# Re-pipelining of the single-pass graph attention (`attend_once`): new stage order and look-ahead on the SP, DVE, ACT and PE queues

A Trainium2 kernel in raw Bass, reviewed for correctness before it was run.

## The reference

~~~python
import numpy as np
import jax
import jax.numpy as jnp
def _softmax(x, axis=-1):
    return jax.nn.softmax(x, axis=axis)
def _gelu(x):
    return jax.nn.gelu(x, approximate=True)
def _silu(x):
    return jax.nn.silu(x)
def _sigmoid(x):
    return jax.nn.sigmoid(x)
def _layernorm(x, axis=-1, eps=1e-05):
    m = jnp.mean(x, axis=axis, keepdims=True)
    v = jnp.var(x, axis=axis, keepdims=True)
    return (x - m) / jnp.sqrt(v + eps)
def _scatter_add(tgt, idx, src, axis=0):
    return tgt.at[idx].add(src)
def _segment_sum(src, seg, n):
    return jax.ops.segment_sum(src, seg, n)
kernel_name = 'mk_gnn_resnorm_d4_gnn_r8_f93c7e'
def setup_inputs(seed: int=0):
    np.random.seed(seed)
    _w = jnp.asarray
    def _rec_inputs():
        import jax
        import jax.numpy as jnp
        _gk = jax.random.key(seed)
        x = -0.000202 + 1 * jax.random.normal(jax.random.fold_in(_gk, 1), (6250, 128), jnp.float32)
        _s = jax.random.randint(jax.random.fold_in(_gk, 2), (50000,), 0, 6250, jnp.int32)
        _d = jax.random.randint(jax.random.fold_in(_gk, 3), (50000,), 0, 6250, jnp.int32)
        _loop = jnp.arange(6250, dtype=jnp.int32)
        src = jnp.concatenate([_s, _d, _loop])
        dst = jnp.concatenate([_d, _s, _loop])
        _o = jnp.argsort(dst, stable=True)
        src = src[_o]
        dst = dst[_o]
        edge_type_40 = jax.random.randint(jax.random.fold_in(_gk, 14), (106250,), 0, 40, jnp.int32)
        return (x, src, dst, edge_type_40)
    x, src, dst, edge_type_40 = _rec_inputs()
    def _L0_gnn_setup():
        import jax, jax.numpy as jnp
        import numpy as np
        N, E, D, R = (6250, 200000, 128, 40)
        DIFFUSION_STEPS = 1
        key = jax.random.key(seed)
        ks = jax.random.split(key, 8)
        return {'h': jax.random.normal(ks[0], (N, D), dtype=jnp.float32), 'rFeatures': jax.random.normal(ks[1], (R, D), dtype=jnp.float32), 'relation_weights': jax.random.normal(ks[2], (R, D, D), dtype=jnp.float32) * (1.0 / np.sqrt(D)), 'loop_weight': jax.random.normal(ks[3], (D, D), dtype=jnp.float32) * (1.0 / np.sqrt(D)), 'norm': jax.random.uniform(ks[4], (N, 1), dtype=jnp.float32), 'edge_src': jax.random.randint(ks[5], (E,), 0, N, dtype=jnp.int32), 'edge_dst': jax.random.randint(ks[6], (E,), 0, N, dtype=jnp.int32), 'edge_type': jax.random.randint(ks[7], (E,), 0, R, dtype=jnp.int32)}
    _L0_gnn_all = _L0_gnn_setup()
    _L0_gnn_in = {k: v for k, v in _L0_gnn_all.items() if k in ('rFeatures', 'relation_weights', 'loop_weight')}
    del _L0_gnn_all
    def _L1_gnn_setup():
        import jax, jax.numpy as jnp
        import numpy as np
        N, E = (6250, 100000)
        IN_DIM, HID, HEADS, OUT_DIM = (128, 64, 4, 128)
        NEG_SLOPE = 0.2
        def _gat_forward(x, edge_index, W, att_src, att_dst, bias, fc_w, fc_b):
            n = x.shape[0]
            h = (x @ W).reshape(n, HEADS, HID)
            loops = jnp.arange(n, dtype=edge_index.dtype)
            src = jnp.concatenate([edge_index[0], loops])
            dst = jnp.concatenate([edge_index[1], loops])
            a_src = jnp.einsum('nhf,hf->nh', h, att_src)
            a_dst = jnp.einsum('nhf,hf->nh', h, att_dst)
            e = jax.nn.leaky_relu(a_src[src] + a_dst[dst], NEG_SLOPE)
            m = jax.ops.segment_max(e, dst, num_segments=n)
            ex = jnp.exp(e - m[dst])
            denom = jax.ops.segment_sum(ex, dst, num_segments=n)
            alpha = ex / denom[dst]
            msg = h[src] * alpha[:, :, None]
            agg = jax.ops.segment_sum(msg, dst, num_segments=n)
            out = agg.reshape(n, HEADS * HID) + bias
            out = jax.nn.relu(out)
            return out @ fc_w + fc_b
        key = jax.random.key(seed)
        ks = jax.random.split(key, 8)
        s = 1.0 / np.sqrt(IN_DIM)
        x = jax.random.normal(ks[0], (N, IN_DIM), dtype=jnp.float32)
        edge_index = jax.random.randint(ks[1], (2, E), 0, N, dtype=jnp.int64)
        W = jax.random.uniform(ks[2], (IN_DIM, HEADS * HID), jnp.float32, -s, s)
        att_src = jax.random.uniform(ks[3], (HEADS, HID), jnp.float32, -s, s)
        att_dst = jax.random.uniform(ks[4], (HEADS, HID), jnp.float32, -s, s)
        bias = jnp.zeros((HEADS * HID,), jnp.float32)
        sf = 1.0 / np.sqrt(HEADS * HID)
        fc_w = jax.random.uniform(ks[5], (HEADS * HID, OUT_DIM), jnp.float32, -sf, sf)
        fc_b = jax.random.uniform(ks[6], (OUT_DIM,), jnp.float32, -sf, sf)
        return {'x': x, 'edge_index': edge_index, 'W': W, 'att_src': att_src, 'att_dst': att_dst, 'bias': bias, 'fc_w': fc_w, 'fc_b': fc_b}
    _L1_gnn_all = _L1_gnn_setup()
    _L1_gnn_in = {k: v for k, v in _L1_gnn_all.items() if k in ('W', 'att_src', 'att_dst', 'bias', 'fc_w', 'fc_b')}
    del _L1_gnn_all
    def _L2_gnn_setup():
        import jax, jax.numpy as jnp
        import numpy as np
        N_NODES = 6250
        N_EDGES = 100000
        F_IN = 128
        N_HEADS = 4
        F_OUT = 32
        key = jax.random.key(seed)
        ks = jax.random.split(key, 6)
        x = jax.random.normal(ks[0], (N_NODES, F_IN), dtype=jnp.float32)
        edge_index = jax.random.randint(ks[1], (2, N_EDGES), 0, N_NODES, dtype=jnp.int64)
        lim = float(np.sqrt(6.0 / (F_IN + N_HEADS * F_OUT)))
        W_proj = jax.random.uniform(ks[2], (F_IN, N_HEADS * F_OUT), jnp.float32, -lim, lim)
        W_skip = jax.random.uniform(ks[3], (F_IN, N_HEADS * F_OUT), jnp.float32, -lim, lim)
        score_src = jax.random.normal(ks[4], (1, N_HEADS, F_OUT), dtype=jnp.float32) * 0.1
        score_tgt = jax.random.normal(ks[5], (1, N_HEADS, F_OUT), dtype=jnp.float32) * 0.1
        bias = jnp.zeros((N_HEADS * F_OUT,), dtype=jnp.float32)
        return {'x': x, 'edge_index': edge_index, 'W_proj': W_proj, 'score_src': score_src, 'score_tgt': score_tgt, 'W_skip': W_skip, 'bias': bias}
    _L2_gnn_all = _L2_gnn_setup()
    _L2_gnn_in = {k: v for k, v in _L2_gnn_all.items() if k in ('W_proj', 'score_src', 'score_tgt', 'W_skip', 'bias')}
    del _L2_gnn_all
    def _L3_gnn_setup():
        import jax, jax.numpy as jnp
        import numpy as np
        K = 8
        NITER = 6
        TAU = 1.0
        EPS = 1e-12
        N_NODES = 6250
        D = 128
        N_EDGES = 62500
        def _factor_normalize(v):
            nrm = jnp.linalg.norm(v, axis=-1, keepdims=True)
            return v / jnp.maximum(nrm, EPS)
        key = jax.random.key(seed)
        kx, ke = jax.random.split(key)
        x = jax.random.normal(kx, (N_NODES, D), dtype=jnp.float32)
        edge_index = jax.random.randint(ke, (2, N_EDGES), 0, N_NODES, dtype=jnp.int64)
        return {'x': x, 'edge_index': edge_index}
    _L3_gnn_all = _L3_gnn_setup()
    _L3_gnn_in = {k: v for k, v in _L3_gnn_all.items() if k in ()}
    del _L3_gnn_all
    return {'x': x, 'src': src, 'dst': dst, 'edge_type_40': edge_type_40, 'L0_gnn_rFeatures': _L0_gnn_in['rFeatures'], 'L0_gnn_relation_weights': _L0_gnn_in['relation_weights'], 'L0_gnn_loop_weight': _L0_gnn_in['loop_weight'], 'L1_gnn_W': _L1_gnn_in['W'], 'L1_gnn_att_src': _L1_gnn_in['att_src'], 'L1_gnn_att_dst': _L1_gnn_in['att_dst'], 'L1_gnn_bias': _L1_gnn_in['bias'], 'L1_gnn_fc_w': _L1_gnn_in['fc_w'], 'L1_gnn_fc_b': _L1_gnn_in['fc_b'], 'L2_gnn_W_proj': _L2_gnn_in['W_proj'], 'L2_gnn_score_src': _L2_gnn_in['score_src'], 'L2_gnn_score_tgt': _L2_gnn_in['score_tgt'], 'L2_gnn_W_skip': _L2_gnn_in['W_skip'], 'L2_gnn_bias': _L2_gnn_in['bias']}
def reference(x, src, dst, edge_type_40, L0_gnn_rFeatures, L0_gnn_relation_weights, L0_gnn_loop_weight, L1_gnn_W, L1_gnn_att_src, L1_gnn_att_dst, L1_gnn_bias, L1_gnn_fc_w, L1_gnn_fc_b, L2_gnn_W_proj, L2_gnn_score_src, L2_gnn_score_tgt, L2_gnn_W_skip, L2_gnn_bias):
    import jax
    import jax.numpy as jnp
    def _L0_gnn_ref(h, rFeatures, relation_weights, loop_weight, norm, edge_src, edge_dst, edge_type):
        import jax, jax.numpy as jnp
        import numpy as np
        N, E, D, R = (6250, 200000, 128, 40)
        DIFFUSION_STEPS = 1
        n, d = h.shape
        r = relation_weights.shape[0]
        seg = edge_dst.astype(jnp.int32) * r + edge_type.astype(jnp.int32)
        for _ in range(DIFFUSION_STEPS):
            S = jax.ops.segment_sum(h[edge_src], seg, num_segments=n * r).reshape(n, r, d)
            cnt = jax.ops.segment_sum(jnp.ones(edge_src.shape, h.dtype), seg, num_segments=n * r).reshape(n, r)
            agg = jnp.einsum('nrd,rdf->nf', S, relation_weights) + cnt @ rFeatures
            h = agg * norm
        h = jax.nn.relu(h + h @ loop_weight)
        return h
    def _L1_gnn_ref(x, edge_index, W, att_src, att_dst, bias, fc_w, fc_b):
        import jax, jax.numpy as jnp
        import numpy as np
        N, E = (6250, 100000)
        IN_DIM, HID, HEADS, OUT_DIM = (128, 64, 4, 128)
        NEG_SLOPE = 0.2
        def _gat_forward(x, edge_index, W, att_src, att_dst, bias, fc_w, fc_b):
            n = x.shape[0]
            h = (x @ W).reshape(n, HEADS, HID)
            loops = jnp.arange(n, dtype=edge_index.dtype)
            src = jnp.concatenate([edge_index[0], loops])
            dst = jnp.concatenate([edge_index[1], loops])
            a_src = jnp.einsum('nhf,hf->nh', h, att_src)
            a_dst = jnp.einsum('nhf,hf->nh', h, att_dst)
            e = jax.nn.leaky_relu(a_src[src] + a_dst[dst], NEG_SLOPE)
            m = jax.ops.segment_max(e, dst, num_segments=n)
            ex = jnp.exp(e - m[dst])
            denom = jax.ops.segment_sum(ex, dst, num_segments=n)
            alpha = ex / denom[dst]
            msg = h[src] * alpha[:, :, None]
            agg = jax.ops.segment_sum(msg, dst, num_segments=n)
            out = agg.reshape(n, HEADS * HID) + bias
            out = jax.nn.relu(out)
            return out @ fc_w + fc_b
        return _gat_forward(x, edge_index, W, att_src, att_dst, bias, fc_w, fc_b)
    def _L2_gnn_ref(x, edge_index, W_proj, score_src, score_tgt, W_skip, bias):
        import jax, jax.numpy as jnp
        import numpy as np
        N_NODES = 6250
        N_EDGES = 100000
        F_IN = 128
        N_HEADS = 4
        F_OUT = 32
        N = x.shape[0]
        H, F = (score_src.shape[1], score_src.shape[2])
        src, tgt = (edge_index[0], edge_index[1])
        proj = (x @ W_proj).reshape(N, H, F)
        s_src = jnp.sum(proj * score_src, axis=-1)
        s_tgt = jnp.sum(proj * score_tgt, axis=-1)
        scores = jax.nn.leaky_relu(s_src[src] + s_tgt[tgt], negative_slope=0.2)
        exp_scores = jnp.exp(scores - jnp.max(scores))
        denom = jax.ops.segment_sum(exp_scores, tgt, num_segments=N)
        att = exp_scores / (denom[tgt] + 1e-16)
        weighted = proj[src] * att[:, :, None]
        out = jax.ops.segment_sum(weighted, tgt, num_segments=N)
        if out.shape[-1] == x.shape[-1]:
            out = out + x[:, None, :]
        else:
            out = out + (x @ W_skip).reshape(N, H, F)
        out = out.reshape(N, H * F) + bias
        return jax.nn.elu(out)
    def _L3_gnn_ref(x, edge_index):
        import jax, jax.numpy as jnp
        import numpy as np
        K = 8
        NITER = 6
        TAU = 1.0
        EPS = 1e-12
        N_NODES = 6250
        D = 128
        N_EDGES = 62500
        def _factor_normalize(v):
            nrm = jnp.linalg.norm(v, axis=-1, keepdims=True)
            return v / jnp.maximum(nrm, EPS)
        n, d = x.shape
        k, dd = (K, d // K)
        src, trg = (edge_index[0], edge_index[1])
        xk = _factor_normalize(x.reshape(n, k, dd))
        z = xk[src]
        u = xk
        for _ in range(NITER):
            p = jax.nn.softmax(jnp.sum(z * u[trg], axis=2) / TAU, axis=1)
            msg = (z * p[:, :, None]).reshape(-1, d)
            agg = jax.ops.segment_sum(msg, trg, num_segments=n)
            u = _factor_normalize(agg.reshape(n, k, dd) + xk)
        return u.reshape(n, d)
    edge_index = jnp.stack([src, dst])
    deg = jnp.maximum(jax.ops.segment_sum(jnp.ones(dst.shape, jnp.float32), dst, num_segments=6250), 1.0)
    deg_isqrt = deg ** (-0.5)
    x = _layernorm(x + _L0_gnn_ref(x, L0_gnn_rFeatures, L0_gnn_relation_weights, L0_gnn_loop_weight, deg_isqrt[:, None], src, dst, edge_type_40), axis=-1)
    x = _layernorm(x + _L1_gnn_ref(x, edge_index, L1_gnn_W, L1_gnn_att_src, L1_gnn_att_dst, L1_gnn_bias, L1_gnn_fc_w, L1_gnn_fc_b), axis=-1)
    x = _layernorm(x + _L2_gnn_ref(x, edge_index, L2_gnn_W_proj, L2_gnn_score_src, L2_gnn_score_tgt, L2_gnn_W_skip, L2_gnn_bias), axis=-1)
    x = _layernorm(x + _L3_gnn_ref(x, edge_index), axis=-1)
    return x
_drawn_inputs = setup_inputs
def setup_inputs(seed=0):
    import zlib
    import numpy as np
    out = dict(_drawn_inputs(seed))
    spreads = {'L1_gnn_bias': (0.0, 0.1), 'L2_gnn_bias': (0.0, 0.1)}
    factors = {'L1_gnn_att_src': 6.124, 'L1_gnn_att_dst': 8.0}
    for name, (base, spread) in spreads.items():
        noise = np.random.default_rng([zlib.crc32(name.encode()), seed]).standard_normal(out[name].shape)
        drawn = base * np.exp(spread * noise) if base else spread * noise
        out[name] = jnp.asarray(drawn.astype(out[name].dtype))
    for name, factor in factors.items():
        out[name] = (out[name] * factor).astype(out[name].dtype)
    return out
~~~

## The kernel before

This version passed the check below.

Parts that the change does not touch are left out, as marked.

~~~python
import concourse.bass as bass
from concourse import mybir
from contextlib import ExitStack
fp32 = mybir.dt.float32
bf16 = mybir.dt.bfloat16
i32 = mybir.dt.int32
ALU = mybir.AluOpType
ACT = mybir.ActivationFunctionType
AX = mybir.AxisListType
DVE_ENGINE = [mybir.EngineType.DVE]
PE_ENGINE = [mybir.EngineType.PE]
P = 128
D = 128
N = 6250
E = 106250
R = 40
HEADS = 4
F1 = 64
F2 = 32
CAPS, CD = 8, 16
ROUTINGS = 6
NT = -(-N // P)
NTP = NT + 1
NP = NTP * P
LAST = N - (NT - 1) * P
EJ = -(-E // P)
ELAST = E - (P - 1) * EJ
SU = 16
EJP = -(-EJ // SU) * SU
RB = 10
EJR = -(-EJ // (2 * RB)) * 2 * RB
NCH = -(-(EJ + NT) // 16) * 16
CQ = 4
NQ = NCH // CQ
RING = 4
SLOTS = P * NCH
OUTSIDE = 1 << 20
SPLIT_W = 3 * HEADS // 2
BIG = 1e30
def sweep(eng, stages, tiles=None):
    def peeled(k):
        if tiles is not None and 0 <= k + tiles.offset < NQ:
# ... lines 43 to 61 left out
def gnn_resnorm_kernel(nc, x_in, src_in, dst_in, type_in, rfeat, relw, loopw,
# ... lines 63 to 65 left out
    with ctx:
        def sb(name, shape, dt, where=ctx):
            return where.enter_context(nc.sbuf_tensor(name, shape, dt))
        def sem(name, where=None):
            if where is None:
                return ctx.enter_context(nc.semaphore(name))
            where.sems.append(nc.alloc_semaphore(name))
# ... lines 73 to 83 left out
        ps = ctx.enter_context(nc.psum_tensor("ps", [P, 8, 512], fp32))
        y_tab = nc.dram_tensor("y_tab", [NP * R, D], fp32, kind="Internal").ap()
        t1_tab = nc.dram_tensor("t1_tab", [NP, HEADS * F1 + HEADS + SPLIT_W], fp32, kind="Internal").ap()
        t2_tab = nc.dram_tensor("t2_tab", [NP, HEADS * F2 + HEADS], fp32, kind="Internal").ap()
        k1_tab = nc.dram_tensor("k1_tab", [NQ, P, CQ, HEADS * F1 + HEADS], fp32, kind="Internal").ap()
        x3_tab = nc.dram_tensor("x3_tab", [NP, D], fp32, kind="Internal").ap()
        z_tab = nc.dram_tensor("z_tab", [NQ, P, CQ * D], fp32, kind="Internal").ap()
        rec_tab = nc.dram_tensor("rec_tab", [SLOTS, 4], i32, kind="Internal").ap()
        dl_tab = nc.dram_tensor("dl_tab", [NCH, P], bf16, kind="Internal").ap()
        oht_tab = nc.dram_tensor("oht_tab", [NQ, P, CQ * P], bf16, kind="Internal").ap()
# ... lines 94 to 102 left out
        with Phase() as ph:
# ... lines 104 to 134 left out
            NB = EJR // RB
# ... lines 136 to 140 left out
            with nc.Block() as block:
# ... lines 142 to 167 left out
                def _(dve):
# ... lines 169 to 229 left out
                    def place(b, s):
# ... lines 231 to 242 left out
                        v.tensor_tensor(run[:], ps[:, 2 * t + 1, 0:NT], run[:], ALU.add).then_inc(s_use, 1)
                        v.tensor_tensor(placed[:, t], placed[:, t], hot[:, t], ALU.mult).then_inc(s_use, 1)
                        dve.wait_ge(s_use, 3 * c + 3)
                        v.tensor_reduce(rank[:, bass.ds(c * RB, RB)], placed[:, t], AX.X, ALU.add)\
# ... lines 247 to 326 left out
            GRP = R * D // 512
            HB = EJP // SU
            y_view = y_tab.rearrange("(t p r) d -> t p (r d)", p=P, r=R)
            with nc.Block() as block:
# ... lines 331 to 383 left out
                def _(dve):
# ... lines 385 to 387 left out
                    def add(i, g):
# ... lines 389 to 392 left out
                        v.tensor_tensor(y_out[:, (g // 2) % 2, g % 2, :], ps[:, g % 4, :],
                                        rf_b[:, (g % GRP) * 512:(g % GRP + 1) * 512], ALU.add).then_inc(s_yc, 1)
                    def stage(h, s):
                        v.tensor_copy(st_row[:, s, :], row_i[:, bass.ds(h * SU, SU)]).then_inc(s_st, 1)
                        v.tensor_copy(st_pay[:, s], pay[:, bass.ds(h * SU, SU), :]).then_inc(s_st, 1)
# ... lines 398 to 406 left out
        with Phase() as ph:
# ... lines 408 to 414 left out
            BL = -(-NCH // P)
# ... lines 416 to 443 left out
        def stage_and_gather(dve, pool, table, rows, ring, st, s_stage, s_gath, s_free, width):
            def stage(q, s):
                if not isinstance(q, int) or q >= RING:
                    dve.wait_ge(s_gath[s], gathered(q, s) - 16 * CQ)
# ... lines 448 to 481 left out
        def project(name, ph, k, weights, width):
# ... lines 483 to 497 left out
            def act_part(act, tile):
                def stage(t, s, early):
                    if not early:
                        act.wait_ge(s_tp, t - 1)
                    nc.scalar.activation(xs[:, s], tile(t), ACT.Copy).then_inc(s_xs, 1)
                tiles(act, stage)
            def pe_part(pe):
                def turn(t, s, early):
                    pe.wait_ge(s_xs, t + 1)
                    if not early:
# ... lines 508 to 583 left out
        with Phase() as ph:
            W = D + 1
# ... lines 586 to 599 left out
            with nc.Block() as block:
# ... lines 601 to 620 left out
                def _(dve):
# ... lines 622 to 624 left out
                    stage, _ = stage_and_gather(dve, None, y_tab, y_row, ring, st, s_stage, s_gath, s_sum, D)
                    def hot(q, s):
                        if not isinstance(q, int) or q >= RING:
                            dve.wait_ge(s_sum, q - (RING - 1))
# ... lines 629 to 648 left out
                def _(pe):
                    def total(q, s):
                        pe.wait_ge(s_hot, q + 1)
                        pe.wait_ge(s_gath[s], gathered(q, s))
# ... lines 653 to 785 left out
        def source_maximum(name, f, t_tab, keep_tab, most):
            W = HEADS * f + HEADS
            RW = W + SPLIT_W
            HP = 3 * HEADS
            with Phase() as ph:
# ... lines 791 to 816 left out
                with nc.Block() as block:
                    @block.sync
                    def _(sp):
                        def keep(q, s):
                            sp.wait_ge(s_gath[s], gathered(q, s))
                            sp.dma_start(keep_tab[bass.ds(q, 1), :, :, :].rearrange("q p c w -> (q p) c w"),
                                         ring[:, s, :, 0:W]).then_inc(s_keep[s], 16)
                        sweep(sp, [(0, keep)])
                        for s in range(RING):
                            sp.wait_ge(s_keep[s], NQ // RING * 16)
                    @block.gpsimd
                    def _(pool):
                        nc.gpsimd.iota(place_no[:], pattern=[[HP, CQ], [1, HEADS]], base=0, channel_multiplier=0,
                                       allow_small_or_imprecise_dtypes=True).then_inc(s_no, 1)
                        def gather(q, s):
# ... lines 832 to 837 left out
                            for c in range(CQ):
                                nc.gpsimd.indirect_dma_start(
                                    out=ring[:, s, c, :], out_offset=None, in_=t_tab,
                                    in_offset=bass.IndirectOffsetOnAxis(ap=st[:, s, c:c + 1], axis=0))\
                                  .then_inc(s_gath[s], 16)
                        sweep(pool, [(0, gather)])
                    @block.vector
                    def _(dve):
# ... lines 846 to 856 left out
                        v.tensor_scalar(far[:], ident[:].unsqueeze(1).broadcast_to([P, HEADS, P]), -BIG, None,
                                        ALU.mult).then_inc(s_ini, 1)
                        stage, _ = stage_and_gather(dve, None, t_tab, src_row, ring, st, s_stage, s_gath,
                                                    s_turn, RW)
                        def other(q, s):
                            if not isinstance(q, int) or q >= RING:
                                dve.wait_ge(s_spread, (q - RING) * CQ + CQ)
                            hot_quad(q, others[:, s], ALU.not_equal).then_inc(s_oth, 1)
                        tiles = Tiles(DVE_ENGINE, 0)
                        def reduce(c):
                            def one(q, s):
# ... lines 868 to 870 left out
                            return one
                        def top(c):
                            def one(q, s):
                                dve.wait_ge(s_red, q * CQ + (c + 1))
# ... lines 875 to 878 left out
                            return one
                        sweep(dve, [(3, stage), (0, reduce(0)), (0, reduce(1)), (0, top(0)), (0, reduce(2)),
                                    (0, top(1)), (0, reduce(3)), (0, top(2)), (2, other), (0, top(3))], tiles)
                    @block.scalar
                    def _(act):
# ... lines 884 to 890 left out
                        def line(q, s):
# ... lines 892 to 894 left out
                            nc.scalar.activation(lines[:, s, :], turned(s), ACT.Copy).then_inc(s_line, 1)
                        sweep(act, [(2, pack), (1, line)])
                    @block.tensor
                    def _(pe):
                        pe.wait_ge(s_ini, 2)
                        def turn(q, s):
                            pe.wait_ge(s_pack, q + 1)
                            if not isinstance(q, int) or q >= 2:
# ... lines 903 to 906 left out
                        def spread(q, s):
                            pe.wait_ge(s_line, q + 1)
                            pe.wait_ge(s_oth, q + 1)
                            for c in range(CQ):
# ... lines 911 to 915 left out
                                nc.tensor.matmul(ps[:, c, :], others[:, s, c, :],
                                                 far[:].rearrange("p h e -> p (h e)"), start=False, stop=True)\
                                  .then_inc(s_spread, 1)
                        sweep(pe, [(1, turn), (0, spread)])
        def target_rows(name, ph, a_src, a_dst, most, exp_n, own):
            both = sb(f"both_{name}", [P, NTP, 2 * HEADS], fp32, ph)
# ... lines 922 to 947 left out
        def attend(name, f, t_tab, keep_tab, exp_n, own):
            hf = HEADS * f
            W = hf + HEADS
            PER = 2 if W <= 256 else 1
            HW = 3 * 2 * HEADS
            DEPTH = PER
            POOL_C = 3 if W > 256 else CQ
            with Phase() as ph:
# ... lines 956 to 984 left out
                with nc.Block() as block:
                    @block.sync
                    def _(sp):
# ... lines 988 to 990 left out
                        def rows(q, s):
# ... lines 992 to 995 left out
                            sp.dma_start(ring[:, s], keep_tab[bass.ds(q, 1), :, :, :]
                                         .rearrange("q p c w -> (q p) c w")).then_inc(s_row[s], 16)
                        def hots_in(q, s):
                            if not isinstance(q, int) or q >= RING:
                                sp.wait_ge(s_turn, q - (RING - 1))
                            sp.sem_inc(s_tick, 1)
                            load_hots(sp, q, s, ohts, s_ohl)
                        sweep(sp, [(1, hots_in), (0, rows)])
                    @block.gpsimd
                    def _(pool):
                        def message(q, s):
                            pool.wait_ge(s_e, q + 1)
                            if not isinstance(q, int) or q >= RING:
                                pool.wait_ge(s_sum, q - (RING - 1))
                            messages(nc.gpsimd, s, 0, POOL_C).then_inc(s_mp, 1)
                        sweep(pool, [(0, message)])
                    @block.vector
                    def _(dve):
# ... lines 1014 to 1017 left out
                        else:
# ... lines 1019 to 1023 left out
                            dve.wait_ge(s_ini, 2)
                        def sent(q, s):
                            dve.wait_ge(s_exp, q + 1)
                            v.tensor_reduce(got[:, s].rearrange("p c w -> p (c w)"),
# ... lines 1028 to 1044 left out
                        def score_cap(q, s):
                            dve.wait_ge(s_s, q * 5 + 4)
                            v.tensor_scalar(sc[:, s], sc[:, s], 0.0, None, ALU.min).then_inc(s_s, 1)
                        def message(q, s):
                            dve.wait_ge(s_e, q + 1)
                            if not isinstance(q, int) or q >= RING:
                                dve.wait_ge(s_sum, q - (RING - 1))
                            messages(v, s, POOL_C, CQ).then_inc(s_mv, 1)
                        tiles = Tiles(DVE_ENGINE, -2)
                        def add(c):
                            def one(q, s):
# ... lines 1056 to 1061 left out
                            return one
                        own_part = [(0, message)] if POOL_C < CQ else []
                        sweep(dve, [(1, sent), (-2, add(0)), (1, score_sum), (-2, add(1)), (1, score_leak),
                                    (-2, add(2)), (1, score_shift), (-2, add(3)), (1, score_cap)] + own_part, tiles)
                    @block.scalar
                    def _(act):
                        def exponential(q, s):
# ... lines 1069 to 1071 left out
                            nc.scalar.activation(msg[:, s, :, hf:W], sc[:, s], ACT.Exp).then_inc(s_e, 1)
                        def hot(q, s):
                            act.wait_ge(s_turn, q + 1)
                            if not isinstance(q, int) or q >= RING:
                                act.wait_ge(s_sum, q - (RING - 1))
                            nc.scalar.activation(hots[:, s].rearrange("p c n -> p (c n)"), turned(s),
                                                 ACT.Copy).then_inc(s_hot, 1)
                        sweep(act, [(1, hot), (1, exponential)])
                    @block.tensor
                    def _(pe):
                        tiles = Tiles(PE_ENGINE, 2)
                        def expand(q, s):
                            pe.wait_ge(s_ohl[s], loaded(q, s))
                            if not isinstance(q, int) or q >= 2:
# ... lines 1086 to 1093 left out
                            for c in range(CQ):
                                turn = nc.tensor.transpose(turned(s)[:, c * P:(c + 1) * P], ohts[:, s, c * P:(c + 1) * P],
                                                           ident_b[:])
                            turn.then_inc(s_turn, 1)
                            last.then_inc(s_exp, 1)
                        def total(q, s):
                            pe.wait_ge(s_mp, q + 1)
                            if POOL_C < CQ:
# ... lines 1102 to 1110 left out
                            last.then_inc(s_sum, 1)
                        sweep(pe, [(2, expand), (-1, total)], tiles)
        def attend_once(name, f, t_tab, a_dst, last_neg, top_neg):
            hf = HEADS * f
            W = hf + HEADS
            PER = 2
            HW = 3 * HEADS
            with Phase() as ph:
# ... lines 1119 to 1132 left out
                one_row = sb(f"one_row_{name}", [1, P], fp32, ph)
                s_l = sem(f"arithmetic_{name}", ph)
                s_ini = sem(f"targets_split_{name}", ph)
                s_stage = sem(f"rows_staged_{name}", ph)
                s_gath = [sem(f"gathered_{name}_{s}", ph) for s in range(RING)]
                s_ohl = [sem(f"hot_transposed_{name}_{s}", ph) for s in range(RING)]
                s_turn = sem(f"hot_turned_{name}", ph)
                s_hot = sem(f"hot_{name}", ph)
                s_exp = sem(f"expanded_{name}", ph)
                s_got = sem(f"sent_{name}_read", ph)
                s_sc = sem(f"scores_{name}", ph)
                s_lt = sem(f"lane_maxima_{name}", ph)
                s_row = sem(f"lane_maxima_turned_{name}", ph)
                s_qt = sem(f"quad_maxima_{name}", ph)
                s_rt = sem(f"running_maxima_{name}", ph)
                s_bc = sem(f"running_maxima_spread_{name}", ph)
                s_neg = sem(f"running_maxima_negated_{name}", ph)
                s_e = sem(f"exponentials_{name}", ph)
                s_m = sem(f"messages_{name}", ph)
                s_sum = sem(f"summed_{name}", ph)
                s_acc = sem(f"added_{name}", ph)
                s_last = sem(f"last_maxima_{name}", ph)
                def sums(s, c):
                    return ps[:, (s % 2) * CQ // PER + c // PER, (c % PER) * W:(c % PER) * W + W]
                def turned(s):
                    return ps[:, 4 + s % 2, 0:CQ * P // 2].bitcast(bf16)
                def expanded(s):
                    return ps[:, 6 + s % 2, 0:CQ * HW]
                def lane_row(s):
                    return ps[0:1, 6 + s % 2, P:2 * P]
                def spread(s):
                    return ps[:, 6 + s % 2, 3 * P:3 * P + 1]
                with nc.Block() as block:
                    @block.sync
                    def _(sp):
                        def hots_in(q, s):
                            if not isinstance(q, int) or q >= RING:
                                sp.wait_ge(s_turn, q - (RING - 1))
                            load_hots(sp, q, s, ohts, s_ohl)
                        sweep(sp, [(1, hots_in)])
                    @block.gpsimd
                    def _(pool):
                        _, gather = stage_and_gather(None, pool, t_tab, src_row, ring, st, s_stage, s_gath, s_m, W)
                        sweep(pool, [(0, gather)])
                    @block.vector
                    def _(dve):
                        v = nc.vector
                        link = linker(dve, s_l)
                        link(v.memset(acc[:], 0.0))
                        link(v.memset(last_neg[:], BIG))
                        link(v.memset(run_top[:], -BIG))
                        link(v.memset(neg[:], BIG))
                        link(v.memset(one_row[:], 1.0))
                        split_bf16(link, a_dst[:], lambda k: exp_n[:, :, k, :], rest[:])
                        v.nop().then_inc(s_ini, 1)
                        stage, _ = stage_and_gather(dve, None, t_tab, src_row, ring, st, s_stage, s_gath, s_m, W)
                        def sent(q, s):
                            dve.wait_ge(s_exp, q + 1)
                            v.tensor_reduce(got[:, s].rearrange("p c w -> p (c w)"),
                                            expanded(s).rearrange("p (c k w) -> p c w k", c=CQ, k=3),
                                            AX.X, ALU.add).then_inc(s_got, 1)
                        def score(q, s):
                            dve.wait_ge(s_gath[s], gathered(q, s))
                            dve.wait_ge(s_got, q + 1)
                            if not isinstance(q, int) or q >= RING:
                                dve.wait_ge(s_e, q - (RING - 1))
                            v.tensor_tensor(sc[:, s], ring[:, s, :, hf:W], got[:, s], ALU.add).then_inc(s_sc, 1)
                            dve.wait_ge(s_sc, 2 * q + 1)
                            v.scalar_tensor_tensor(out=sc[:, s], in0=sc[:, s], scalar=0.2, in1=sc[:, s],
                                                   op0=ALU.mult, op1=ALU.max).then_inc(s_sc, 1)
                            dve.wait_ge(s_sc, 2 * q + 2)
                            v.tensor_reduce(lane_top[:, s, :], sc[:, s], AX.XY, ALU.max).then_inc(s_lt, 1)
                        def top(q, s):
                            dve.wait_ge(s_row, q + 1)
                            v.tensor_reduce(quad_top[0:1, s:s + 1], lane_row(s), AX.X, ALU.max).then_inc(s_qt, 1)
                            dve.wait_ge(s_qt, q + 1)
                            before = (s - 1) % RING
                            v.tensor_tensor(run_top[0:1, s:s + 1], quad_top[0:1, s:s + 1],
                                            run_top[0:1, before:before + 1], ALU.max).then_inc(s_rt, 1)
                        def message(q, s):
                            dve.wait_ge(s_e, q + 1)
                            if not isinstance(q, int) or q >= RING:
                                dve.wait_ge(s_sum, q - (RING - 1))
                            v.tensor_tensor(
                                msg[:, s, :, 0:hf].rearrange("p c (h f) -> p c h f", f=f),
                                ring[:, s, :, 0:hf].rearrange("p c (h f) -> p c h f", f=f),
                                msg[:, s, :, hf:W].unsqueeze(3).broadcast_to([P, CQ, HEADS, f]), ALU.mult)\
                             .then_inc(s_m, 1)
                        tiles = Tiles(DVE_ENGINE, -1)
                        def add(c):
                            def one(q, s):
                                if c == 0:
                                    dve.wait_ge(s_sum, q + 1)
                                if c or not isinstance(q, int) or q >= 1:
                                    dve.wait_ge(s_acc, q * CQ + c)
                                a = acc[:, bass.ds(tiles[s, c], 1), 0:W].rearrange("p t w -> p (t w)")
                                if c == 0:
                                    v.scalar_tensor_tensor(out=a, in0=a, scalar=fade[:, s:s + 1], in1=sums(s, c),
                                                           op0=ALU.mult, op1=ALU.add).then_inc(s_acc, 1)
                                else:
                                    v.tensor_tensor(a, sums(s, c), a, ALU.add).then_inc(s_acc, 1)
                                if c or not isinstance(q, int) or q >= 1:
                                    dve.wait_ge(s_last, q * CQ + c)
                                v.tensor_copy(last_neg[:, bass.ds(tiles[s, c], 1)], neg[:, s:s + 1])\
                                 .then_inc(s_last, 1)
                            return one
                        sweep(dve, [(3, stage), (1, sent), (-1, add(0)), (0, score), (-1, add(1)), (-1, add(2)),
                                    (0, top), (-1, add(3)), (0, message)], tiles)
                        dve.wait_ge(s_acc, NQ * CQ)
                        dve.wait_ge(s_last, NQ * CQ)
                        at = (NQ - 1) % RING
                        v.tensor_copy(top_neg[:], neg[:, at:at + 1]).then_inc(s_l, 1)
                    @block.scalar
                    def _(act):
                        def shift(q, s):
                            act.wait_ge(s_bc, q + 1)
                            nc.scalar.activation(neg[:, s:s + 1], spread(s), ACT.Copy, scale=-1.0).then_inc(s_neg, 1)
                            act.wait_ge(s_neg, q + 1)
                            before = (s - 1) % RING
                            nc.scalar.activation(fade[:, s:s + 1], neg[:, before:before + 1], ACT.Exp,
                                                 bias=neg[:, s:s + 1], scale=-1.0)
                            if not isinstance(q, int) or q >= RING:
                                act.wait_ge(s_sum, q - (RING - 1))
                            nc.scalar.activation(msg[:, s, :, hf:W], sc[:, s], ACT.Exp,
                                                 bias=neg[:, s:s + 1]).then_inc(s_e, 1)
                        def hot(q, s):
                            act.wait_ge(s_turn, q + 1)
                            if not isinstance(q, int) or q >= RING:
                                act.wait_ge(s_sum, q - (RING - 1))
                            nc.scalar.activation(hots[:, s].rearrange("p c n -> p (c n)"), turned(s),
                                                 ACT.Copy).then_inc(s_hot, 1)
                        sweep(act, [(0, hot), (0, shift)])
                    @block.tensor
                    def _(pe):
                        tiles = Tiles(PE_ENGINE, 1)
                        pe.wait_ge(s_ini, 1)
                        def expand(q, s):
                            pe.wait_ge(s_ohl[s], loaded(q, s))
                            if not isinstance(q, int) or q >= 2:
                                pe.wait_ge(s_got, q - 1)
                            for c in range(CQ):
                                last = nc.tensor.matmul(
                                    ps[:, 6 + s % 2, c * HW:(c + 1) * HW], ohts[:, s, c * P:(c + 1) * P],
                                    exp_n[:, bass.ds(tiles[s, c], 1), :, :].rearrange("p t k w -> p (t k w)"),
                                    start=True, stop=True)
                            last.then_inc(s_exp, 1)
                        def turn(q, s):
                            if not isinstance(q, int) or q >= 2:
                                pe.wait_ge(s_hot, q - 1)
                            for c in range(CQ):
                                last = nc.tensor.transpose(turned(s)[:, c * P:(c + 1) * P],
                                                           ohts[:, s, c * P:(c + 1) * P], ident_b[:])
                            last.then_inc(s_turn, 1)
                        def lanes(q, s):
                            pe.wait_ge(s_lt, q + 1)
                            nc.tensor.transpose(lane_row(s), lane_top[:, s, :], ident[:]).then_inc(s_row, 1)
                        def spread_top(q, s):
                            pe.wait_ge(s_rt, q + 1)
                            nc.tensor.matmul(spread(s), one_row[:], run_top[0:1, s:s + 1], start=True, stop=True)\
                              .then_inc(s_bc, 1)
                        def total(q, s):
                            pe.wait_ge(s_m, q + 1)
                            pe.wait_ge(s_hot, q + 1)
                            if not isinstance(q, int) or q >= 2:
                                pe.wait_ge(s_acc, (q - 1) * CQ)
                            for c in range(CQ):
                                last = nc.tensor.matmul(sums(s, c), hots[:, s, c, :], msg[:, s, c, :],
                                                        start=True, stop=True)
                            last.then_inc(s_sum, 1)
                        sweep(pe, [(1, expand), (1, turn), (0, lanes), (0, spread_top), (0, total)], tiles)
        with Phase() as l1:
            a_src = sb("a_src1", [P, NTP, HEADS], fp32, l1)
            a_dst = sb("a_dst1", [P, NTP, HEADS], fp32, l1)
            most = sb("most1", [P, NTP, HEADS], fp32, l1)
            own = sb("own1", [P, NTP, HEADS], fp32, l1)
            exp_n = sb("exp_n1", [P, NTP, 3, 2 * HEADS], bf16, l1)
            with Phase() as ph:
                attention_tables("t1", ph, F1, w1, att_s.rearrange("h f -> (h f)"), att_d.rearrange("h f -> (h f)"),
                                 None, t1_tab, a_src, a_dst, None, True)
            source_maximum("m1", F1, t1_tab, k1_tab, most)
            with Phase() as ph:
                target_rows("n1", ph, a_src, a_dst, most, exp_n, own)
            attend("e1", F1, t1_tab, k1_tab, exp_n, own)
        with Phase() as ph:
            HF = HEADS * F1
            g1 = sb("g1", [P, NTP, HF], fp32, ph)
            wf = sb("wf", [P, 2, D], fp32, ph)
            b_b = sb("b1_b", [P, HF], fp32, ph)
            fb_b = sb("fb_b", [P, D], fp32, ph)
            den = sb("den1", [P, NTP, HEADS], fp32, ph)
            s_w = sem("fc_in", ph)
            s_l = sem("arithmetic_f1", ph)
            s_g = sem("g_ready", ph)
            s_b = sem("bias_added_1", ph)
            act_p, pe_p, dve_p = project("f1", ph, 2, wf, D)
            with nc.Block() as block:
                @block.sync
                def _(sp):
                    sp.dma_start(wf[:], fcw.rearrange("(k d) n -> d k n", d=P)).then_inc(s_w, 16)
                    sp.dma_start(b_b[:], bias1.unsqueeze(0).broadcast_to([P, HF])).then_inc(s_w, 16)
                    sp.dma_start(fb_b[:], fcb.unsqueeze(0).broadcast_to([P, D])).then_inc(s_w, 16)
                    sp.wait_ge(s_w, 48)
                @block.vector
                def _(dve):
                    v = nc.vector
                    link = linker(dve, s_l)
                    dve.wait_ge(s_w, 48)
                    link(v.reciprocal(den[:], acc[:, :, HF:HF + HEADS]))
                    link(v.tensor_tensor(g1[:].rearrange("p t (h f) -> p t h f", f=F1),
# ... lines 1342 to 1425 left out
        with Phase() as l3:
# ... lines 1427 to 1465 left out
            def route(name, rounds, gathers):
                with Phase() as ph:
# ... lines 1468 to 1509 left out
                    with nc.Block() as block:
                        @block.sync
                        def _(sp):
                            def body(r):
                                def hots_in(q, s):
                                    if not isinstance(q, int) or q >= RING:
                                        sp.wait_ge(s_turn, r * NQ + (q - (RING - 1)))
# ... lines 1517 to 1530 left out
                                if rounds > 1:
                                    sp.wait_ge(s_go, r + 1)
                                    sp.sem_inc(s_tick, 1)
                                sweep(sp, [(3, hots_in), (0, keep)] if gathers else [(1, hots_in), (0, source)])
                            rounds_of(sp, body)
                            if gathers:
# ... lines 1537 to 1539 left out
                        def _(pool):
                            if gathers:
                                def gather(q, s):
# ... lines 1543 to 1548 left out
                                    for c in range(CQ):
                                        nc.gpsimd.indirect_dma_start(
                                            out=z[:, s, c * D:(c + 1) * D], out_offset=None, in_=x3_tab,
                                            in_offset=bass.IndirectOffsetOnAxis(ap=st[:, s, c:c + 1], axis=0))\
                                          .then_inc(s_z[s], 16)
                                sweep(pool, [(0, gather)])
                            else:
                                def body(r):
                                    def message(q, s):
                                        pool.wait_ge(s_e, r * NQ + (q + 1))
                                        if not isinstance(q, int) or q >= RING:
                                            pool.wait_ge(s_sum, r * NQ + (q - (RING - 1)))
                                        nc.gpsimd.tensor_tensor(
# ... lines 1562 to 1564 left out
                                            ALU.mult).then_inc(s_msg, 1)
                                    sweep(pool, [(0, message)])
                                rounds_of(pool, body)
                        @block.vector
                        def _(dve):
                            v = nc.vector
                            LINKS = 4
                            def body(r):
                                def stage(q, s):
                                    if not isinstance(q, int) or q >= RING:
                                        dve.wait_ge(s_z[s], gathered(q, s) - 16 * CQ)
# ... lines 1576 to 1589 left out
                                def share_inverse(q, s):
                                    dve.wait_ge(s_e, r * NQ + (q + 1))
                                    v.reciprocal(tot[:, s, :], tot[:, s, :]).then_inc(s_p, 1)
                                def message(q, s):
                                    dve.wait_ge(s_e, q + 1)
                                    if not isinstance(q, int) or q >= RING:
                                        dve.wait_ge(s_sum, q - (RING - 1))
                                    v.tensor_tensor(msg[:, s, :].rearrange("p (k c) -> p k c", c=CD),
                                                    z[:, s, :].rearrange("p (k c) -> p k c", c=CD),
                                                    ex[:, s, :].unsqueeze(2).broadcast_to([P, CQ * CAPS, CD]),
                                                    ALU.mult).then_inc(s_msg, 1)
                                tiles = Tiles(DVE_ENGINE, -2)
                                def add(c):
                                    def one(q, s):
# ... lines 1604 to 1613 left out
                                round_link = linker(dve, s_l, r * LINKS)
                                late = [(0, message)] if gathers else []
                                early = [(4, stage)] if gathers else []
                                sweep(dve, early + [(-2, add(0)), (1, product), (-2, add(1)), (0, share_inverse),
                                                    (-2, add(2)), (1, reduce), (-2, add(3))] + late, tiles)
                                dve.wait_ge(s_acc, (r + 1) * (CQ * NQ))
# ... lines 1620 to 1625 left out
                        def _(act):
                            def body(r):
# ... lines 1628 to 1635 left out
                                def exponential(q, s):
# ... lines 1637 to 1643 left out
                                    last.then_inc(s_e, 1)
                                def hot(q, s):
                                    act.wait_ge(s_turn, r * NQ + (q + 1))
                                    act.wait_ge(s_p, r * NQ + (q + 1))
# ... lines 1648 to 1660 left out
                        def _(pe):
                            def body(r):
                                tiles = Tiles(PE_ENGINE, 2)
                                def expand(q, s):
                                    pe.wait_ge(s_wide, r * NQ + (q + 1))
                                    if not isinstance(q, int) or q >= RING:
# ... lines 1667 to 1672 left out
                                    last.then_inc(s_exp, 1)
                                def turn(q, s):
                                    pe.wait_ge(s_ohl[s], r * per + loaded(q, s))
                                    if not isinstance(q, int) or q >= 2:
# ... lines 1677 to 1680 left out
                                    last.then_inc(s_turn, 1)
                                def total(q, s):
                                    pe.wait_ge(s_msg, r * NQ + (q + 1))
                                    pe.wait_ge(s_hot, r * NQ + (q + 1))
# ... lines 1685 to 1719 left out
_INS = ["x", "src", "dst", "edge_type_40", "L0_gnn_rFeatures", "L0_gnn_relation_weights",
# ... lines 1721 to 1723 left out
def kernel(**inputs):
# ... lines 1725 to 1729 left out
    for name in _INS:
        a = _np.ascontiguousarray(inputs[name])
        arrays[f"in_{name}"] = a
        args.append(nc.dram_tensor(f"in_{name}", a.shape, mybir.dt.from_np(a.dtype), kind="ExternalInput").ap())
    args.append(nc.dram_tensor("out", [N, D], fp32, kind="ExternalOutput").ap())
# ... lines 1735 to 1738 left out
~~~

## The change

The change lengthens the software pipeline of `attend_once` so that the running-maximum chain (score, lane turn, top, spread, exponential) is not held up by the summing matmuls and accumulator adds. PE now expands and turns the one-hots two quads ahead and sums one quad late. ACT copies the next quad's hots after the current shift, and DVE adds two quads late, between the links of the maximum chain. The `Tiles` offsets and the one-hot loads move along with the stages.

~~~diff
--- before.py
+++ after.py
@@ -1168,9 +1168,9 @@
                         def hots_in(q, s):
                             if not isinstance(q, int) or q >= RING:
                                 sp.wait_ge(s_turn, q - (RING - 1))
                             load_hots(sp, q, s, ohts, s_ohl)
-                        sweep(sp, [(1, hots_in)])
+                        sweep(sp, [(2, hots_in)])
                     @block.gpsimd
                     def _(pool):
                         _, gather = stage_and_gather(None, pool, t_tab, src_row, ring, st, s_stage, s_gath, s_m, W)
                         sweep(pool, [(0, gather)])
@@ -1217,9 +1217,9 @@
                                 msg[:, s, :, 0:hf].rearrange("p c (h f) -> p c h f", f=f),
                                 ring[:, s, :, 0:hf].rearrange("p c (h f) -> p c h f", f=f),
                                 msg[:, s, :, hf:W].unsqueeze(3).broadcast_to([P, CQ, HEADS, f]), ALU.mult)\
                              .then_inc(s_m, 1)
-                        tiles = Tiles(DVE_ENGINE, -1)
+                        tiles = Tiles(DVE_ENGINE, -2)
                         def add(c):
                             def one(q, s):
                                 if c == 0:
                                     dve.wait_ge(s_sum, q + 1)
@@ -1235,10 +1235,10 @@
                                     dve.wait_ge(s_last, q * CQ + c)
                                 v.tensor_copy(last_neg[:, bass.ds(tiles[s, c], 1)], neg[:, s:s + 1])\
                                  .then_inc(s_last, 1)
                             return one
-                        sweep(dve, [(3, stage), (1, sent), (-1, add(0)), (0, score), (-1, add(1)), (-1, add(2)),
-                                    (0, top), (-1, add(3)), (0, message)], tiles)
+                        sweep(dve, [(3, stage), (0, score), (-2, add(0)), (-2, add(1)), (0, top), (-2, add(2)),
+                                    (-2, add(3)), (1, sent), (0, message)], tiles)
                         dve.wait_ge(s_acc, NQ * CQ)
                         dve.wait_ge(s_last, NQ * CQ)
                         at = (NQ - 1) % RING
                         v.tensor_copy(top_neg[:], neg[:, at:at + 1]).then_inc(s_l, 1)
@@ -1260,12 +1260,12 @@
                             if not isinstance(q, int) or q >= RING:
                                 act.wait_ge(s_sum, q - (RING - 1))
                             nc.scalar.activation(hots[:, s].rearrange("p c n -> p (c n)"), turned(s),
                                                  ACT.Copy).then_inc(s_hot, 1)
-                        sweep(act, [(0, hot), (0, shift)])
+                        sweep(act, [(0, shift), (1, hot)])
                     @block.tensor
                     def _(pe):
-                        tiles = Tiles(PE_ENGINE, 1)
+                        tiles = Tiles(PE_ENGINE, 2)
                         pe.wait_ge(s_ini, 1)
                         def expand(q, s):
                             pe.wait_ge(s_ohl[s], loaded(q, s))
                             if not isinstance(q, int) or q >= 2:
@@ -1298,9 +1298,9 @@
                             for c in range(CQ):
                                 last = nc.tensor.matmul(sums(s, c), hots[:, s, c, :], msg[:, s, c, :],
                                                         start=True, stop=True)
                             last.then_inc(s_sum, 1)
-                        sweep(pe, [(1, expand), (1, turn), (0, lanes), (0, spread_top), (0, total)], tiles)
+                        sweep(pe, [(0, lanes), (-1, total), (0, spread_top), (2, expand), (2, turn)], tiles)
         with Phase() as l1:
             a_src = sb("a_src1", [P, NTP, HEADS], fp32, l1)
             a_dst = sb("a_dst1", [P, NTP, HEADS], fp32, l1)
             most = sb("most1", [P, NTP, HEADS], fp32, l1)
~~~

## The check

The check is the build for the chip, then a run in the instruction-level simulator with its race detector on. The run must end, and the outputs must be finite and agree with the reference within bounds. The ways it can end:

A. it passes
B. a data race: two accesses to the same memory (SBUF, PSUM or DRAM) that nothing orders, a PSUM bank conflict among them
C. a semaphore race: a wait that different increments can meet, or an increment or clear that is not ordered with a wait and can change what the wait sees
D. deadlock or hang: instructions wait on each other for ever, whether the build finds the cycle, the simulator stops, or the run times out
E. NaN or inf turns up in an output or on the way
F. wrong values: finite, but they differ from the reference by more than the check allows
G. a read of memory that was never written or still holds another tile's data, or an access out of bounds
H. the build refuses the kernel: no space, an operand or instruction that the hardware rules do not allow, or a check of the builder such as low-precision accumulation
I. the chip stops the program with an error

## The review, before the run

Notation: at step k the new orders are as follows.
- PE: lanes(k), total(k-1), spread_top(k), expand(k+2), turn(k+2).
- DVE: stage(k+3), score(k), add0 and add1(k-2), top(k), add2 and add3(k-2), sent(k+1), message(k).
- ACT: shift(k), hot(k+1).

**Deadlock.** No cycle found.
- total(k-1) needs message(k-1) (DVE step k-1), hot(k-1) (ACT step k-2) and adds of k-3 (DVE step k-1).
- add0(k-2) needs total(k-2), which PE ran at step k-1.
- expand(k+2) needs sent(k), from DVE step k-1.
- turn(k+2) needs hot(k), from ACT step k-1.
- sent(k+1) needs expand(k+1), from PE step k-1.

**Tile registers.** `Tiles(PE_ENGINE, 2)` matches `(2, expand)`, and `Tiles(DVE_ENGINE, -2)` matches `(-2, add)`. `attend` already uses both offsets.

**SBUF rings (4 slots).**
- `ohts`: the load of q waits for turn(q-4), which follows expand(q-4) on PE. Safe.
- `hots` and `msg`: writers wait on `s_sum, q - (RING - 1)`. Safe.
- `sc` and `lane_top`: score waits on `s_e`, which lies beyond lanes of q-4. Safe.
- `fade` and `neg`: add(q) now reads them at step q+2. shift(q+4) follows top(q+4) through `s_rt` and `s_bc`. add0(q+1) has by then waited `s_last` past every add of q. Safe.
- `run_top[before]`: message(k-1) waits `s_e`, which depends on the earlier `s_rt`. Safe.
- `ring`: freed by `s_m` as before.

**Semaphores.** Each counter keeps one incrementing engine and the same values per q. The SP look-ahead adds no unordered increment, since hots_in(q+4) still waits for turn(q).

**PSUM banks 0 to 3 (`sums`).** total(k-1) and add(k-2) have opposite parity. `pe.wait_ge(s_acc, (q - 1) * CQ)` closes reuse after two quads. Safe.

**Banks 4 and 5 (`turned`).** turn(k+2) waits `s_hot, q - 1`, so hot(k) has read the bank. Safe.

**Banks 6 and 7.** This place deserves the least trust. Three regions share bank `6 + s % 2`: `expanded` in columns 0:48, `lane_row` in 128:256 and `spread` at column 384. PE writes all three. DVE reads the first two and ACT reads `spread`.

- lanes(k) follows score(k), hence sent(k) and, through message(k-1), shift(k-2). Safe.
- spread_top(k) waits `s_rt`, so top(k) has read. Safe.
- sent(k+1) reads the opposite parity to shift(k). Safe.
- expand(k+2) has the same parity as shift(k). It comes directly after spread_top(k) on PE, and its only waits are `pe.wait_ge(s_ohl[s], loaded(q, s))` and `pe.wait_ge(s_got, q - 1)`. The first concerns the one-hot load. The second says only that sent(k) read the bank, one step earlier. Neither says that ACT has finished `activation(neg[:, s:s + 1], spread(s), ...)` of quad k.

With k=0, spread_top(0) writes bank 6 and raises `s_bc` to 1. ACT then starts shift(0), reading column 384 of bank 6. Besides the one-hot load, PE needs only `s_got >= 1`, already met, and starts expand(2), writing columns 0:48 of bank 6 on all partitions.

The old order closed this. expand(k+2) came after total(k), whose `pe.wait_ge(s_m, q + 1)` implies message(k), then `s_e`, then shift(k). Now total(k) comes a step later, and the total(k-1) before spread_top(k) proves only shift(k-1).

The columns are disjoint, so no value is overwritten. The Trainium skill's "PSUM — Partial Sum Buffer" page nevertheless counts a TensorE write beside a ScalarE read in one bank and quadrant as a collision even at disjoint columns. A wait of expand on `s_neg` of quad q-2 would order it.

**Numerics, shapes, layout.** Unchanged. The bits cleared by `start=True` do not matter, because every matmul here is a group of its own.

Chances: A 12%, B 80%, C 2%, D 3%, E 0.5%, F 1%, G 1%, H 0.3%, I 0.2%.

Forecast: B

## The result

The version failed with a data race.

~~~text
PsumBankConflict: PSUM bank conflict (core 0): Activation READ(ps) and the earlier PE WRITE(ps) both use PSUM bank 6, partitions 0-31, and nothing orders them: the earlier instruction is PE instruction #11742 and engine Activation is only synchronized with PE instructions through #11738. Two engines may not access one 2048-byte PSUM bank within the same 32-partition quadrant at the same time, reads included and whether or not their bytes overlap (here partitions 0-127 on PE and 0-127 on Activation): the bank is one single-ported RAM per partition and the hardware does not arbitrate. On trn2 the NEFF runs to completion and NRT reports TRAINIUM_NC_ERROR_TYPE_PSUM_COLLISION (NRT_EXEC_COMPLETED_WITH_ERR, code 1004), a colliding read can return corrupted data and a colliding Activation or DVE write is mostly dropped; measured for every pairing of a PE write, an Activation read or write and a DVE read or write in one block, clean across quadrants and across banks. Order the two with a semaphore wait, or put them on different banks. (neuron-cc's scheduler fences such pairs, in a pass concourse does not run; Tile serializes the accesses to each PSUM bank.)
Prior Instruction I-10252 :  PE Matmult out=[dt.float32@ps_set+3108:[[4096, 128], [1, 12]]] in=[dt.bfloat16@exp_n_e2_set:R[PE_tmp_10250][[600, 128], [1, 12]], dt.bfloat16@ohts_e2_set+1408:[[2048, 128], [1, 128]]] start_tensor_calc=True stop_tensor_calc=True tile_size=(128, 128) tile_position=(0, 0)  update:S[expanded_e2]++1
Current Instruction I-9965 : ACT Activation wait:S[running_maxima_spread_e2]>=1 out=[dt.float32@neg_e2_set:[[4, 128], [1, 1]]] in=[dt.float32@ps_set+3456:[[4096, 128], [1, 1]], 0, -1, 0] func=ActivationFunctionType.Copy  update:S[running_maxima_negated_e2]++1
~~~

## The repair

A later version passed the same check. Against the failing version:

~~~diff
--- before.py
+++ after.py
@@ -1155,19 +1155,19 @@
                 def sums(s, c):
                     return ps[:, (s % 2) * CQ // PER + c // PER, (c % PER) * W:(c % PER) * W + W]
                 def turned(s):
                     return ps[:, 4 + s % 2, 0:CQ * P // 2].bitcast(bf16)
                 def expanded(s):
                     return ps[:, 6 + s % 2, 0:CQ * HW]
                 def lane_row(s):
                     return ps[0:1, 6 + s % 2, P:2 * P]
                 def spread(s):
-                    return ps[:, 6 + s % 2, 3 * P:3 * P + 1]
+                    return ps[:, (s % 2) * CQ // PER, 3 * P:3 * P + 1]
                 with nc.Block() as block:
                     @block.sync
                     def _(sp):
                         def hots_in(q, s):
                             if not isinstance(q, int) or q >= RING:
                                 sp.wait_ge(s_turn, q - (RING - 1))
                             load_hots(sp, q, s, ohts, s_ohl)
                         sweep(sp, [(2, hots_in)])
                     @block.gpsimd
~~~

## Why

**The two instructions.** The Activation access is `ps_set+3456`. That is 6·512 + 384, so it is bank 6, column 384. It writes `neg_e2` at offset 0 and waits `S[running_maxima_spread_e2]>=1`, so it is the first instruction of `shift(0)`, reading `spread(0)`.

The PE access is `ps_set+3108`, which is 6·512 + 36. With HW = 12 this is bank 6, columns 36 to 47, so c = 3 of `expand`. Its one-hots start at 1408 = 2·512 + 3·128, which gives s = 2. Quad 6 also has s = 2, but it would need `s_got >= 5`. `sent(4)` lies behind `message(2)` on DVE, which waits for `s_e`, so `expand(6)` cannot come before `shift(0)`. The write is therefore `expand(2)`.

**Why nothing orders them.** The new PE sweep is `[(0, lanes), (-1, total), (0, spread_top), (2, expand), (2, turn)]`.
1. At step 0, `spread_top(0)` writes bank 6 and raises `s_bc` to 1, which releases `shift(0)` on ACT.
2. The next PE stage is `expand(2)`, again in bank `6 + s % 2` = 6. Its waits are `pe.wait_ge(s_ohl[s], loaded(q, s))` and `pe.wait_ge(s_got, q - 1)`, here `s_got >= 1`.
3. The first wait concerns a DMA. The second is met by `sent(0)`, one step earlier on DVE. Neither mentions ACT's read of `spread(0)`.

The tool's gap from #11738 to #11742 would fit the four matmuls of `expand(2)` following `spread_top(0)`. How those numbers are counted is not shown.

In the old sweep `total(k)` stood between `spread_top(k)` and `expand(k+2)`. Its `pe.wait_ge(s_m, q + 1)` implies `message(k)`, then `s_e`, then `shift(k)`. With `total` at -1, the last `total` before `expand(k+2)` is `total(k-1)`, and that proves no more than `shift(k-1)`, a read of the other bank. The order had been a side effect of stage position, with no wait of its own.

**The repair.** One line changes: `spread` moves to `ps[:, (s % 2) * CQ // PER, 3 * P:3 * P + 1]`, bank 0 for even quads and bank 2 for odd ones. ACT no longer touches banks 6 and 7. There, `expand(k+2)` follows `sent(k)` through `s_got` and `top(k)` through the `s_rt` wait in `spread_top(k)`.

The new home is shared with `sums`, which fills columns 0:264 (W = 132, two per bank), so column 384 is free. The accesses there are ordered by waits already present:
- `add(0)` and `add(1)` of k-2 read this bank. They come before `top(k)` on DVE, so `s_rt` puts them ahead of `spread_top(k)`.
- `add(2)` and `add(3)` of k-2 run after `top(k)`, but they read the next bank, because `c // PER` is 1.
- `total(k)` rewrites the bank only after `s_m`, hence after `s_e` and `shift(k)`.
- `add(k)` follows `total(k)`.

The repair is therefore a cure: it separates the colliding banks and adds no unordered pair in the new ones. It keeps the whole new pipeline order, so the DVE, ACT and SP sweeps and the `Tiles` offsets did not need to change.

A wait in `expand` on `s_neg >= q - 1` for q >= 2 would also order the pair, at the price of holding PE for ACT. Not run. How often the two accesses would really overlap, and whether any value would have come out wrong, is not settled.

## On a chip

Yes, when the two accesses overlap in time: the run would end with the collision status 1004, and ACT's read of the running maximum could return wrong data, which would then enter `neg`, `fade` and the exponentials. This rests on the tool message and on the Trainium skill's "PSUM — Partial Sum Buffer", which reports such collisions as measured even at disjoint columns; how often this kernel would hit the window is not shown.

## The review in hindsight

The review was right in letter, bank, quads and mechanism. The deciding step was to list all three regions of bank `6 + s % 2` with every reading engine, and then to ask of each wait in `expand` which engine's progress it proves: "Neither says that ACT has finished `activation(neg[:, s:s + 1], spread(s), ...)` of quad k." The k=0 trip it worked out is the pair the tool printed: `shift(0)` at column 384 against `expand(2)` in columns 0:48.

It also found why the earlier version passed, namely the `s_m` wait of `total(k)`, which the new order moves one step later. Its suggested remedy, a wait on `s_neg`, differs from the repair that was shown and was not run.

## What to carry to other kernels

When stages of a software pipeline are reordered or given a different look-ahead, list for each PSUM bank every engine that touches it and rework which wait orders each pair. A pair may have been ordered only by a stage that used to stand in between. Disjoint columns do not separate two engines in one bank and quadrant. Moving a small region to another bank works only if that bank's other readers and writers are ordered around it, by waits already there or added, as `top` after the first two adds was here.
